# A change to a kernel

A Trainium2 kernel in Tile. Each change is traced through the code before it is run; then its result is given, and at the end why.

## The inputs

From the reference program:

~~~python
kernel_name = 'mk_gnn_resnorm_d2_gnn_r8_4ca959'
~~~

The reference program's inputs, by name, type and shape:

~~~text
x: float32 [1250, 512]
src: int32 [40000]
dst: int32 [40000]
edge_attr_64: float32 [40000, 64]
L0_gnn_ln1_g: float32 [512]
L0_gnn_ln1_b: float32 [512]
L0_gnn_Wl: float32 [512, 512]
L0_gnn_Wr: float32 [512, 512]
L0_gnn_att: float32 [8, 64]
L0_gnn_gat_bias: float32 [512]
L0_gnn_ln2_g: float32 [512]
L0_gnn_ln2_b: float32 [512]
L0_gnn_W1: float32 [512, 2048]
L0_gnn_b1: float32 [2048]
L0_gnn_W2: float32 [2048, 512]
L0_gnn_b2: float32 [512]
L1_gnn_W_e: float32 [64, 512]
L1_gnn_b_e: float32 [512]
L1_gnn_W1: float32 [512, 1024]
L1_gnn_b1: float32 [1024]
L1_gnn_g1: float32 [1024]
L1_gnn_beta1: float32 [1024]
L1_gnn_W2: float32 [1024, 512]
L1_gnn_b2: float32 [512]
L1_gnn_g2: float32 [512]
L1_gnn_beta2: float32 [512]
L1_gnn_eps: float32 []
~~~

## The kernel

This version passes the check below. Parts that the changes do not touch are left out, as marked.

~~~python
from contextlib import ExitStack
import concourse.bass as bass
import concourse.tile as tile
from concourse import mybir
from concourse._compat import with_exitstack
F32 = mybir.dt.float32
BF16 = mybir.dt.bfloat16
I32 = mybir.dt.int32
AF = mybir.ActivationFunctionType
OP = mybir.AluOpType
AX = mybir.AxisListType
PSUM = bass.MemoryType.PSUM
DRAM = bass.MemoryType.DRAM
P = 128
N = 1250
D = 512
# ... lines 17 to 36 left out
def general_path(ctx, tc, x, src, dst, edge_attr, ln1_g, ln1_b, Wl, Wr, att, gat_bias,
# ... lines 38 to 44 left out
    def scatter(table, idx, rows, bound, group, fill):
# ... lines 46 to 50 left out
        after(s, [fill], "the table is filled first")
# ... lines 52 to 65 left out
    const = ctx.enter_context(tc.tile_pool(name="const", bufs=1))
# ... lines 67 to 69 left out
    def row(ap, n, name, pool=const):
# ... lines 71 to 75 left out
    ident = const.tile([P, P], F32, name="ident")
    nc.vector.tensor_scalar(ident, jp, 0.0, None, op0=OP.is_equal)
    identb = const.tile([P, P], BF16, name="identb")
    nc.vector.tensor_copy(identb, ident)
# ... lines 80 to 94 left out
    att_b = row(att, D, "att_b")
    gatb_b = row(gat_bias, D, "gatb_b")
    ln2g_b = row(ln2_g, D, "ln2g_b")
    ln2b_b = row(ln2_b, D, "ln2b_b")
    b2_b = row(b2, D, "b2_b")
    be_b = row(b_e, D, "be_b")
    eps1 = row(eps, 1, "eps1")
    nc.vector.tensor_scalar(eps1, eps1, 1.0, None, op0=OP.add)
    cols = const.tile([P, 52], F32, name="cols")
    with tc.tile_pool(name="colsp", bufs=1) as cp, tc.tile_pool(name="colsq", bufs=1, space=PSUM) as cq:
        rows = cp.tile([52, P], F32, name="rows")
        at = 0
        for v, n in ((b1, 16), (c1, 8), (g1, 8), (beta1, 8), (c2, 4), (g2, 4), (beta2, 4)):
            nc.sync.dma_start(rows[at:at + n, :], v.rearrange("(k p) -> k p", p=P))
            at += n
        pt = cq.tile([P, 52], F32, name="pt")
        nc.tensor.transpose(pt, rows, ident[:52, :52])
# ... lines 112 to 121 left out
    with tc.tile_pool(name="fillp", bufs=1) as fp:
# ... lines 123 to 134 left out
    with ExitStack() as s1:
        wp = s1.enter_context(tc.tile_pool(name="wp", bufs=1))
        np_ = s1.enter_context(tc.tile_pool(name="np", bufs=2))
# ... lines 138 to 141 left out
        ln1g_b = row(ln1_g, D, "ln1g_b", wp)
        ln1b_b = row(ln1_b, D, "ln1b_b", wp)
        sp = s1.enter_context(tc.tile_pool(name="sp", bufs=1))
# ... lines 145 to 162 left out
        for t0 in range(0, ET, TG):
# ... lines 164 to 171 left out
            nc.scalar.copy(cnt[:, :, ts], pc.rearrange("q j l -> q l j"))
# ... lines 173 to 181 left out
        for t0 in range(0, ET, TG):
# ... lines 183 to 185 left out
            nc.scalar.copy(rec[:, :, 0], s_i[:, ts])
            nc.scalar.copy(rec[:, :, 1], d_f[:, ts])
            rank = sw.tile([EP, TG], F32, name="rank")
            for t1 in range(t0, t0 + TG, 4):
                pr = sq.tile([EP, 4, P], F32, name="pr")
                for j in range(4):
                    nc.tensor.transpose(pr[:, j, :EP], d_f[:, t1 + j:t1 + j + 1].to_broadcast([EP, EP]),
                                        ident[:EP, :EP])
                for j in range(4):
                    same = sw.tile([EP, EP], BF16, name="same")
# ... lines 196 to 199 left out
            for t1 in range(t0, t0 + TG, 8):
# ... lines 201 to 204 left out
                nc.scalar.copy(ohT, ph[:, :, :EP])
# ... lines 206 to 221 left out
        for b in range(NB):
# ... lines 223 to 229 left out
            for k in range(KD):
                nc.tensor.transpose(pt[:, k, :pn], h[:pn, k * P:(k + 1) * P], ident[:pn, :pn])
            hT = np_.tile([P, KD, P], F32, name="hT")
            nc.scalar.copy(hT[:, :, :pn], pt[:, :, :pn])
            for w, table in ((wl, xl_t), (wr, xr_t)):
                pm = nq.tile([P, D], F32, name="pm")
                for k in range(KD):
                    nc.tensor.matmul(pm[:pn], hT[:, k, :pn], w[:, k, :], start=(k == 0), stop=(k == KD - 1))
                o = np_.tile([P, D], F32, name="xo", bufs=3)
                nc.scalar.copy(o[:pn], pm[:pn])
# ... lines 240 to 248 left out
    with ExitStack() as s2:
        ip = s2.enter_context(tc.tile_pool(name="ip", bufs=2))
        ep = s2.enter_context(tc.tile_pool(name="ep", bufs=2))
        eq = s2.enter_context(tc.tile_pool(name="eq", bufs=2, space=PSUM))
        IC = 80
        for t0 in range(0, NT, IC):
# ... lines 255 to 259 left out
            if rec_read is None:
# ... lines 261 to 274 left out
        def same_dst(pool, psum, t0, n):
            pb = psum.tile([P, 4, P], F32, name="pb")
            for j in range(n):
                nc.tensor.transpose(pb[:, j, :], dst_f[:, t0 + j:t0 + j + 1].to_broadcast([P, P]), ident)
            S = pool.tile([P, 4, P], F32, name="S")
            nc.vector.tensor_tensor(S[:, :n, :], pb[:, :n, :],
                                    dst_f[:, t0:t0 + n, None].to_broadcast([P, n, P]), op=OP.is_equal)
            return S
        for g0 in range(0, NT, G):
# ... lines 284 to 304 left out
            nc.tensor.transpose(pd[:r], d8[:, :r], ident)
            dT = ep.tile([G * HEADS, P], F32, name="dT")
            nc.scalar.copy(dT[:r], pd[:r])
# ... lines 308 to 312 left out
            nc.tensor.transpose(pe[:r], sc[:, :g, :].rearrange("p t h -> p (t h)"), ident)
# ... lines 314 to 319 left out
            nc.tensor.transpose(pm[:, :r], top[:r], ident[:r, :r])
            mx = ep.tile([P, G, HEADS], F32, name="mx")
            nc.scalar.copy(mx[:, :g, :].rearrange("p t h -> p (t h)"), pm[:, :r])
            nc.vector.tensor_sub(sc[:, :g, :], sc[:, :g, :], mx[:, :g, :])
            nc.scalar.activation(sc[:, :g, :], sc[:, :g, :], AF.Exp)
            for q0 in range(0, g, 4):
                n = min(4, g - q0)
                t0 = g0 + q0
                S = same_dst(ep, eq, t0, n)
# ... lines 329 to 333 left out
                for j in range(n):
                    ps = eq.tile([P, D], F32, name="pnum", bufs=3)
                    nc.tensor.matmul(ps, S[:, j, :], xl[:, q0 + j, :], start=True, stop=True)
                    nc.tensor.matmul(pn_[:, j, :], S[:, j, :], sc[:, q0 + j, :], start=True, stop=True)
                    nc.scalar.copy(put[:, j, 0:D], ps)
                nc.scalar.copy(put[:, :n, D:D + HEADS], pn_[:, :n, :])
                nc.scalar.copy(put[:, :n, D + HEADS:], mx[:, q0:q0 + n, :])
# ... lines 341 to 359 left out
    with ExitStack() as s3:
# ... lines 361 to 375 left out
        for c, m in TC:
            p1 = mq.tile([HEADS, P], F32, name="p1", tag="small")
            nc.tensor.transpose(p1[:, :m], first[:m, c:c + 1].to_broadcast([m, HEADS]), ident[:m, :m])
            nc.vector.tensor_copy(dT[:, c * P:c * P + m], p1[:, :m])
            p2 = mq.tile([HEADS, P], F32, name="p2", tag="small")
            nc.tensor.transpose(p2[:, :m], part[:m, c, D + HEADS:TW], ident[:m, :m])
# ... lines 382 to 395 left out
        for c, m in TC:
            p3 = mq.tile([P, HEADS], F32, name="p3", tag="small")
            nc.tensor.transpose(p3[:m], top[:, c * P:c * P + m], ident[:HEADS, :HEADS])
# ... lines 399 to 404 left out
        nc.scalar.activation(scl, scl, AF.Exp)
# ... lines 406 to 411 left out
        for b in range(NB):
# ... lines 413 to 416 left out
            after(ld, att_puts if att_read is None else [att_read], "all rows are there")
# ... lines 418 to 435 left out
            nc.scalar.activation(w[:pn], w[:pn], AF.Exp)
# ... lines 437 to 454 left out
    with ExitStack() as s3:
        mp = s3.enter_context(tc.tile_pool(name="mp2", bufs=1))
        mw = s3.enter_context(tc.tile_pool(name="mw2", bufs=3))
        hp = s3.enter_context(tc.tile_pool(name="hp", bufs=2))
        hq = s3.enter_context(tc.tile_pool(name="hq", bufs=2, space=PSUM))
# ... lines 460 to 463 left out
        for n0, nn in NCH:
            hT = hp.tile([P, KD, 512], F32, name="hT3", bufs=1)
            blocks = range(n0 // P, (n0 + nn + P - 1) // P)
            for b in blocks:
# ... lines 468 to 474 left out
                for k in range(KD):
                    nc.tensor.transpose(pt[:, k, :pn], h[:pn, k * P:(k + 1) * P], ident[:pn, :pn])
                nc.vector.tensor_copy(hT[:, :, b * P - n0:b * P - n0 + pn], pt[:, :, :pn])
            uT = hp.tile([P, FF // P, 512], F32, name="uT", bufs=1)
            for f in range(FF // P):
                pu = hq.tile([P, 512], F32, name="pu", bufs=3)
                for k in range(KD):
                    nc.tensor.matmul(pu[:, :nn], w1[:, k, f * P:(f + 1) * P], hT[:, k, :nn],
                                     start=(k == 0), stop=(k == KD - 1))
                nc.scalar.activation(uT[:, f, :nn], pu[:, :nn], AF.Gelu, bias=b1_c[:, f:f + 1])
            for b in blocks:
                pn = PN[b]
                o = b * P - n0
                py = hq.tile([P, D], F32, name="py")
                for f in range(FF // P):
                    nc.tensor.matmul(py[:pn], uT[:, f, o:o + pn], w2[:, f, :],
# ... lines 491 to 494 left out
                nc.vector.tensor_add(xv, xv, py[:pn])
# ... lines 496 to 506 left out
    vp = ctx.enter_context(tc.tile_pool(name="vp", bufs=1))
# ... lines 508 to 512 left out
    with ExitStack() as s4:
        fp = s4.enter_context(tc.tile_pool(name="fp", bufs=3))
        fq = s4.enter_context(tc.tile_pool(name="fq", bufs=2, space=PSUM))
# ... lines 516 to 518 left out
        for t0 in range(0, NT, 4):
# ... lines 520 to 528 left out
            for i in range(0, n, 2):
                w = min(2, n - i) * ED
                nc.tensor.transpose(pt[:w, i // 2, :], ea[:, i:i + w // ED, :].rearrange("p t c -> p (t c)"), ident)
                nc.scalar.copy(eaT[:w, i // 2, :], pt[:w, i // 2, :])
            S = same_dst(fp, fq, t0, n)
# ... lines 534 to 540 left out
            for j in range(n):
                ps = fq.tile([P, D], F32, name="ps5")
                nc.tensor.matmul(ps, S[:, j, :], xs[:, j, :], start=True, stop=True)
                if j % 2:
                    nc.vector.tensor_copy(put[:, j, :], ps)
                else:
                    nc.scalar.copy(put[:, j, :], ps)
# ... lines 548 to 551 left out
    with ExitStack() as s5:
        lp = s5.enter_context(tc.tile_pool(name="lp", bufs=1))
# ... lines 554 to 559 left out
        hT = lp.tile([P, KD, N], F32, name="hT5")
        agg_read = None
        for b in range(NB):
# ... lines 563 to 566 left out
            after(ld, agg_puts if agg_read is None else [agg_read], "all rows are there")
# ... lines 568 to 574 left out
            for k in range(KD):
                nc.tensor.transpose(pt[:, k, :pn], h[:pn, k * P:(k + 1) * P], ident[:pn, :pn])
            nc.scalar.copy(hT[:, :, ns], pt[:, :, :pn])
# ... lines 578 to 599 left out
        z1 = layer(hT, KD, v1, 2 * KD, c1_c, g1_c, beta1_c, "z1")
# ... lines 601 to 603 left out
        for b in range(NB):
            pn = PN[b]
            pt = lq.tile([P, D], F32, name="pt7", tag="pt6")
            for k in range(KD):
                nc.tensor.transpose(pt[:pn, k * P:(k + 1) * P], z2[:, k, b * P:b * P + pn], ident)
# ... lines 609 to 620 left out
KO = [sum(KB[:b]) for b in range(NB)]
# ... lines 622 to 625 left out
CX = CH + 1
# ... lines 627 to 630 left out
GN = 20
ORDER = range(NB - 1, -1, -1)
# ... lines 633 to 638 left out
def gnn_kernel(ctx, tc, x, src, dst, edge_attr, ln1_g, ln1_b, Wl, Wr, att, gat_bias,
# ... lines 640 to 662 left out
    const = ctx.enter_context(tc.tile_pool(name="const", bufs=1))
    def row(ap, n, name, pool=const):
# ... lines 665 to 669 left out
    ident = const.tile([P, P], F32, name="ident")
# ... lines 671 to 705 left out
    with ExitStack() as s0:
        kl = s0.enter_context(tc.tile_pool(name="kl", bufs=1))
        hT = kl.tile([P, KD, N], F32, name="hT")
# ... lines 709 to 715 left out
        xn = kl.tile([P, D], F32, name="xn")
# ... lines 717 to 719 left out
        xs = [kl.tile([P, HEADS, CX], F32, name=f"xo{b}") for b in range(NB)]
        t = kl.tile([P, HEADS, CH], F32, name="t")
        kp = s0.enter_context(tc.tile_pool(name="kp", bufs=1))
        kq = s0.enter_context(tc.tile_pool(name="kq", bufs=1, space=PSUM))
        lq = s0.enter_context(tc.tile_pool(name="lq", bufs=2, space=PSUM))
        V, A, T = (inorder(e) for e in (nc.vector, nc.scalar, nc.tensor))
# ... lines 726 to 736 left out
        at = 0
        for v, n in ((b1, 16), (c1, 8), (g1, 8), (beta1, 8), (c2, 4), (g2, 4), (beta2, 4),
                     (ln1_g, 4), (ln1_b, 4), (ln2_g, 4), (ln2_b, 4), (gat_bias, 4)):
            nc.sync.dma_start(rows[at:at + n, :], v.rearrange("(k p) -> k p", p=P))
            at += n
# ... lines 742 to 752 left out
        V.tensor_scalar(ident, jp, 0.0, None, op0=OP.is_equal)
        V.memset(ones, 1.0)
        V.memset(ln_eps, LN_EPS)
        same = kp.tile([P, 2, P], F32, name="same")
# ... lines 757 to 773 left out
        held = kp.tile([P, 1], F32, name="held")
        V.tensor_scalar(held, free, -1.0, 1.0, op0=OP.mult, op1=OP.add)
        past = kp.tile([P, 1], F32, name="past")
        V.tensor_scalar(past, free, float(KB[0]), None, op0=OP.mult)
# ... lines 778 to 780 left out
        V.tensor_scalar(f_d, ident[:EP, :EP], f_f, None, op0=OP.mult)
        pa = kq.tile([P, KD], F32, name="pa", tag="pka")
        T.transpose(pa, att_r, ident[:KD, :KD])
# ... lines 784 to 798 left out
        line = kp.tile([P, NB], I32, name="line")
# ... lines 800 to 835 left out
        def normed(engine, *blocks):
            for b in blocks:
                pn = PN[b]
                if engine is V:
# ... lines 840 to 845 left out
        def turned(n0, nn):
            for k in range(KD):
                pt = lq.tile([P, 512], F32, name="pt1")
                for b in range(n0 // P, (n0 + nn + P - 1) // P):
                    pn = PN[b]
                    T.transpose(pt[:, b * P - n0:b * P - n0 + pn], hn[:pn, b, k * P:(k + 1) * P], ident[:pn, :pn])
                A.activation(hT[:, k, n0:n0 + nn], pt[:, :nn], AF.Identity,
                             scale=cols[:, 52 + k:53 + k], bias=cols[:, 56 + k:57 + k])
        pms = {}
        def product(b):
            pms[b] = pm = lq.tile([P, D], F32, name="pm")
            for k in range(KD):
                T.matmul(pm[:PN[b]], hT[:, k, b * P:b * P + PN[b]], wl[:, k, :], start=(k == 0), stop=(k == KD - 1))
        def taken(b):
            A.copy(xs[b][:PN[b], :, 1:], pms.pop(b)[:PN[b]].rearrange("p (h c) -> p h c", c=CH))
# ... lines 861 to 871 left out
        for k in range(KD):
            pt = lq.tile([P, KD, P], F32, name="pt1")
            for r in range(KD):
                T.transpose(pt[:, r, :], w_in[:, r, k * P:(k + 1) * P], ident)
            A.copy(w_t[:, k, :], pt.rearrange("p r n -> p (r n)"))
        stats(0, 1, 2, 3)
        for r in range(KD):
# ... lines 879 to 883 left out
            A.copy(wl[:, r, :], pm.rearrange("p k n -> p (k n)"))
# ... lines 885 to 894 left out
        T.transpose(pt, rows, ident[:72, :72])
        A.copy(cols, pt)
# ... lines 897 to 905 left out
        taken(0)
# ... lines 907 to 912 left out
        taken(1)
# ... lines 914 to 926 left out
        V.tensor_mul(kd, ident[:, None, :].to_broadcast([P, NB, P]), key[:, :, None].to_broadcast([P, NB, P]))
# ... lines 928 to 940 left out
        taken(2)
# ... lines 942 to 968 left out
        taken(3)
        A.copy(q_b, pq.rearrange("p k n -> p (k n)"))
# ... lines 971 to 977 left out
        taken(4)
        product(5)
        taken(5)
        product(6)
        taken(6)
# ... lines 983 to 1006 left out
        V.scalar_tensor_tensor(sl[:, 0:1], sl[:, 0:1], held, past, op0=OP.mult, op1=OP.add)
# ... lines 1008 to 1012 left out
        V.scalar_tensor_tensor(sl[:, 2:3], sl[:, 2:3], held, sv[:, 2:3], op0=OP.mult, op1=OP.add)
        V.tensor_scalar(v_c, so[:, :, 2], float(N - 1), None, op0=OP.min)
        gather(xn, hn_t, v_c[:, NB - 1:NB])
        V.tensor_tensor(full, so[:, :, 1], most, op=OP.is_gt)
        V.tensor_sub(past, sv[:, 1:2], past)
        V.scalar_tensor_tensor(sl[:, 1:2], past, 0.0, sl[:, 1:2], op0=OP.max, op1=OP.add)
# ... lines 1019 to 1021 left out
        taken(7)
# ... lines 1023 to 1039 left out
        taken(8)
        pt = lq.tile([P, KD, P], F32, name="pt1")
        for k in range(KD):
            T.transpose(pt[:, k, :], xn[:, k * P:(k + 1) * P], ident)
# ... lines 1044 to 1048 left out
        taken(9)
# ... lines 1050 to 1055 left out
        A.copy(rT, pr)
# ... lines 1057 to 1059 left out
        A.copy(nxr9[:, :, 1:], pm.rearrange("p k n -> p (k n)").rearrange("p (h c) -> p h c", c=CH))
        pu_ = lq.tile([P, KD, P], F32, name="pt1")
        for k in range(KD):
            T.transpose(pu_[:, k, :], orders[2][:, k, :], ident)
        A.copy(sgn, q_b.rearrange("p (h c) -> p h c", c=CH)[:, :, LEFT:RIGHT])
        A.copy(undo, pu_)
# ... lines 1066 to 1068 left out
        A.copy(gcols, pg)
    def short_path():
        with ExitStack() as sa:
            fast = sa.enter_context(tc.tile_pool(name="fast", bufs=1))
            fdram = sa.enter_context(tc.tile_pool(name="fdram", bufs=1, space=DRAM))
            xb_t = fdram.tile([N + 1, D], F32, name="xb_t")
            xo_t = fdram.tile([NP, D], F32, name="xo_t")
            eps1 = row(eps, 1, "eps1", fast)
            nc.vector.tensor_scalar(eps1, eps1, 1.0, None, op0=OP.add)
            back = fast.tile([P, P], F32, name="back")
            nc.vector.tensor_scalar(back, jp, float(-V0), None, op0=OP.is_equal)
            lone = fast.tile([P, 1], F32, name="lone")
            nc.vector.tensor_scalar(lone, jp[:, 0:1], float(-VN), -0.1 * BIG, op0=OP.is_le, op1=OP.mult)
            s2 = sa.enter_context(ExitStack())
            early = {}
            with ExitStack() as s1:
                V, A, T = attention(s1, xb_t, xo_t, back, lone, lambda: begin(s2, early))
            second(s2, early, xb_t, xo_t, eps1, back, V, A, T)
    H2 = P // 2
    def attention(s1, xb_t, xo_t, back, lone, follow):
        sg = s1.enter_context(ExitStack())
        gp = sg.enter_context(tc.tile_pool(name="gp", bufs=GB, side="right"))
        ap = s1.enter_context(tc.tile_pool(name="ap", bufs=1))
        sp = s1.enter_context(tc.tile_pool(name="sp", bufs=3))
        bp = s1.enter_context(tc.tile_pool(name="bp", bufs=1))
        aq = s1.enter_context(tc.tile_pool(name="aq", bufs=1, space=PSUM))
        V, A, T, G = (inorder(e) for e in (nc.vector, nc.scalar, nc.tensor, nc.gpsimd))
        def get(rows, table, idx):
            return G.indirect_dma_start(out=rows, out_offset=None, in_=table,
                                        in_offset=bass.IndirectOffsetOnAxis(ap=idx, axis=0))
        def heads(t):
            return t.rearrange("p (h c) -> p h c", c=CH)
        none = bp.tile([1, D], F32, name="none", tag="t")
        V.memset(none, -NEG)
        nc.sync.dma_start(xb_t[N:N + 1, :], none)
        low = ap.tile([P, HEADS], F32, name="low")
        V.memset(low, -0.1 * BIG)
        be_b = row(b_e, D, "be_b", ap)
        b2_1 = ap.tile([1, D], F32, name="b2_1")
        nc.sync.dma_start(b2_1, b2[None, :])
        one = ap.tile([1, P], F32, name="one")
        V.memset(one, 1.0)
        fold = ap.tile([P, H2], F32, name="fold")
        V.tensor_add(fold, ident[:, 0:H2], ident[:, H2:P])
        w1 = ap.tile([P, KD, FF], F32, name="w1")
        w2 = ap.tile([P, FF // P, D], F32, name="w2")
        def load_ffn(ins):
            for k in range(KD):
                after(nc.sync.dma_start(w1[:, k, :], W1[k * P:(k + 1) * P, :]), [ins], "behind the first gathers")
            for f in range(0, FF // P, 4):
                after(nc.sync.dma_start(w2[:, f:f + 4, :], W2[f * P:(f + 4) * P, :].rearrange("(f p) d -> p f d", p=P)),
                      [ins], "behind the first gathers")
        def normed_of(b):
            blk = dict(b=b, xn=bp.tile([P, D], F32, name="xn"))
            get(blk["xn"], hn_t, v_c[:, b:b + 1])
            return blk
        def slots_of(b):
            s_n = ap.tile([P, KB[0]], I32, name="s_n")
            s_f = ap.tile([P, KB[0]], F32, name="s_f")
            get(s_n[:, 0:KB[b]], src_v, w_i[:, b:b + 1])
            for _ in range(3):
# ... lines 1130 to 1135 stand in the diff
            yield "late"
            while held["ps"] == 2:
                yield
                yield "late"
            held["ps"] += 1
        def xr_of(blk):
            yield from place()
            pt = aq.tile([P, KD, P], F32, name="pt1", tag="pu", bufs=4)
            for k in range(KD):
                T.transpose(pt[:, k, :], blk["xn"][:, k * P:(k + 1) * P], ident)
            yield
            xT = bp.tile([P, KD, P], F32, name="xT", tag="t")
            for k in range(KD):
                A.activation(xT[:, k, :], pt[:, k, :], AF.Identity,
                             scale=ncols[:, k:k + 1], bias=ncols[:, KD + k:KD + k + 1])
            held["ps"] -= 1
            yield from place()
            pm = aq.tile([P, D], F32, name="pm", tag="pu", bufs=4)
            for k in range(KD):
                T.matmul(pm, xT[:, k, :], wr[:, k, :], start=(k == 0), stop=(k == KD - 1))
            yield
            blk["nxr"] = nxr = bp.tile([P, HEADS, CX], F32, name="nxr") if blk["b"] % 2 == 0 else nxr9
            A.copy(nxr[:, :, 1:], heads(pm))
            held["ps"] -= 1
            V.memset(nxr[:, :, 0:1], -NEG)
        def wr_order():
            w_t = w1[:, 0, :].rearrange("p (k d) -> p k d", k=KD)
            yield "late"
            pts = []
            for k in range(KD):
                pts.append(aq.tile([P, KD, P], F32, name="pt1", tag="pu", bufs=4))
                for r in range(KD):
                    T.transpose(pts[k][:, r, :], wr[:, r, k * P:(k + 1) * P], ident)
            yield
            for k in range(KD):
                A.copy(w_t[:, k, :], pts[k].rearrange("p r n -> p (r n)"))
            yield "late"
            pms = []
            for r in range(KD):
                pms.append(aq.tile([P, KD, P], F32, name="pm", tag="pu", bufs=4))
                for k in range(KD):
                    T.matmul(pms[r][:, k, :], w_t[:, k, r * P:(r + 1) * P], order[:, k, :], start=True, stop=True)
            yield
# ... lines 1179 to 1191 stand in the diff
            V.scalar_tensor_tensor(rs[:, 1:2], mv[:, 0:1], -1.0, rs[:, 0:1], op0=OP.mult, op1=OP.mult)
# ... lines 1193 to 1200 stand in the diff
                T.transpose(pt[:, k, :], acc[:, k * P:(k + 1) * P], ident)
            yield
            aT = bp.tile([P, KD, P], F32, name="aT")
            for k in range(KD):
                A.activation(aT[:, k, :], pt[:, k, :], AF.Identity, bias=gcols[:, k:k + 1])
            held["ps"] -= 1
            yield
            yield from place()
            px = aq.tile([P, KD, P], F32, name="px", tag="pu", bufs=4)
            for k in range(KD):
                T.matmul(px[:, k, :], aT[:, k, :], undo[:, k, :], start=True, stop=True)
            for _ in range(3):
                yield
            V.tensor_add(acc, px.rearrange("p k n -> p (k n)"), blk["xx"])
            held["ps"] -= 1
            held["head"] = 0
            while held["h"]:
                yield
            held["h"] = 1
            h = bp.tile([P, D], F32, name="h")
            yield from norm(blk["acc"], h)
            y = blk["xx"]
            V.tensor_add(y, y, blk["acc"])
            held["acc"] -= 1
            while held["hT"] == 2:
                yield
            held["hT"] += 1
            yield from place()
            pt = aq.tile([P, KD, P], F32, name="pt2", tag="pu", bufs=4)
            for k in range(KD):
                T.transpose(pt[:, k, :], h[:, k * P:(k + 1) * P], ident)
            held["h"] = 0
            yield
            hT = bp.tile([P, KD, P], F32, name="hT", bufs=2)
            for k in range(KD):
                A.activation(hT[:, k, :], pt[:, k, :], AF.Identity,
                             scale=cols[:, 60 + k:61 + k], bias=cols[:, 64 + k:65 + k])
            held["ps"] -= 1
            ready.append((blk["b"], y, hT))
        def body_of(b, y, hT):
            py = aq.tile([P, D], F32, name="py")
            held["py"] = 1
            nf = FF // P
            pus, uTs = [], []
            T.matmul(py, one, b2_1, start=True, stop=False)
            for f in range(nf + 3):
                if f < nf:
                    pus.append(aq.tile([P, P], F32, name="pu", tag="pu", bufs=4))
                    for k in range(KD):
                        T.matmul(pus[f], w1[:, k, f * P:(f + 1) * P], hT[:, k, :], start=(k == 0), stop=(k == KD - 1))
                if 0 < f <= nf:
                    uTs.append(bp.tile([P, P], F32, name="uT", bufs=4))
                    A.activation(uTs[f - 1], pus[f - 1], AF.Gelu, bias=cols[:, f - 1:f])
                if f == nf:
                    held["hT"] -= 1
                    if not b:
                        A.activation(sp.tile([P, 1], F32, name="none_"), ln_eps, AF.Sqrt)
                if f >= 3:
                    T.matmul(py, uTs[f - 3], w2[:, f - 3, :], start=False, stop=(f == nf + 2))
                yield
            others.append(end_of(b, y, py))
# ... lines 1262 to 1270 stand in the diff
            V.tensor_add(xb, xo, be_b)
            for _ in range(4 if b else 0):
                yield
            s = G.indirect_dma_start(
                out=xb_t, out_offset=bass.IndirectOffsetOnAxis(ap=v_i[:, b:b + 1], axis=0),
                in_=xb, in_offset=None, bounds_check=N - 1, oob_is_err=False)
            tc.declare_no_dep(s.ins, group="xb", reason="rows are unique")
            tc.add_to_no_dep_group("xb", s.ins)
        def step(t):
            got = next(t, 0)
            if got == 0:
                others.remove(t)
            elif got == "late":
                lates.append(t)
        def step_others():
            if done and not held["head"]:
                held["head"] = 1
                others.append(head_of(done.pop(0)))
            for t in list(others):
                step(t)
        def step_lates():
            todo = list(lates)
            lates.clear()
            for t in todo:
                step(t)
        def part():
            if not going and ready and not held["py"]:
                going.append(body_of(*ready.pop(0)))
            if going and next(going[0], 0) == 0:
                going.pop()
        def drain(what, most):
            while held[what] > most:
                step_others()
                part()
                step_lates()
        def scores(g, c):
            c0, cn = g["cuts"][c]
            xg = gp.tile([P, CN, XW], F32, name="xg")
            for j in range(cn):
                at = KO[g["b"]] + g["k0"] + c0 + j
                get(xg[:, j, :], xl_t, src_i[:, at:at + 1])
            z = ap.tile([P, CN, XW], F32, name="z")
            z4, x4 = (t.rearrange("p n (h c) -> p n h c", c=CX)[:, :cn] for t in (z, xg))
            nxr = g["blk"]["nxr"]
            for op, c_, d_ in ((OP.max, 0, RIGHT + 1), (OP.min, RIGHT + 1, CX)):
                V.tensor_tensor(z4[:, :, :, c_:d_], x4[:, :, :, c_:d_],
                                nxr[:, None, :, c_:d_].to_broadcast([P, cn, HEADS, d_ - c_]), op=op)
            zm = z4[:, :, :, LEFT + 1:RIGHT + 1]
            V.tensor_tensor(zm, zm, sgn[:, None, :, :].to_broadcast([P, cn, HEADS, MID]), op=OP.mult)
            V.tensor_reduce(g["S"][:, c0:c0 + cn, :].rearrange("p n h -> p (n h)"),
                            z[:, :cn, :].rearrange("p n (h c) -> p (n h) c", c=CX), axis=AX.X, op=OP.add)
            g["xg"].append(xg)
        def softmax(g):
            n, S, blk = g["n"], g["S"], g["blk"]
            m_old = blk["m"]
            m = sp.tile([P, HEADS], F32, name="m")
            V.tensor_reduce(m, S[:, :n, :].rearrange("p n h -> p h n"), axis=AX.X, op=OP.max)
            V.tensor_tensor(m, m, m_old, op=OP.max)
            V.tensor_copy(S[:, n, :], m_old)
            blk["m"] = m
# ... lines 1331 to 1337 stand in the diff
        def add_up(g, j, i):
# ... lines 1339 to 1355 stand in the diff
                    xv = row_of(g, j)
                    for h in range(HEADS):
                        A.activation(xv[:, h, :], xv[:, h, :], AF.Copy, scale=w[:, j, h:h + 1])
# ... lines 1359 to 1378 stand in the diff
                drain("acc", 2)
                held["acc"] += 1
                blk["den"] = gd
                blk["acc"] = bp.tile([P, D], F32, name="acc", bufs=3)
                ins = A.copy(blk["acc"], pacc)
                if g["b"] == ORDER[0]:
                    load_ffn(ins)
                return
            acc = blk["acc"]
            den = sp.tile([P, HEADS], F32, name="den")
            V.tensor_mul(den, blk["den"], r)
            V.tensor_add(den, den, gd)
            blk["den"] = den
            if not g["last"]:
                V.tensor_mul(heads(acc), heads(acc), r[:, :, None].to_broadcast([P, HEADS, CH]))
                V.tensor_add(acc, acc, pacc)
                return
            rd = sp.tile([P, 2, HEADS], F32, name="rd")
            V.tensor_scalar(rd[:, 0, :], den, 1e-16, None, op0=OP.add)
            V.reciprocal(rd[:, 0, :], rd[:, 0, :])
            V.tensor_mul(rd[:, 1, :], rd[:, 0, :], r)
            if g["b"] == NB - 1:
                V.tensor_mul(heads(acc), heads(acc), r[:, :, None].to_broadcast([P, HEADS, CH]))
                V.tensor_add(acc, acc, pacc)
                pa = aq.tile([P, D], F32, name="pa", tag="pu", bufs=4)
                T.matmul(pa, back, acc, start=True, stop=True)
                pd = aq.tile([P, 2, HEADS], F32, name="pd", tag="pu", bufs=4)
                T.matmul(pd[:, 0, :], back, den, start=True, stop=True)
                T.matmul(pd[:, 1, :], back, blk["m"], start=True, stop=True)
                over["acc"] = ap.tile([P, D], F32, name="oacc")
                A.copy(over["acc"], pa)
                over["den"] = ap.tile([P, HEADS], F32, name="oden")
                A.copy(over["den"], pd[:, 0, :])
                over["m"] = ap.tile([P, HEADS], F32, name="om")
                A.activation(over["m"], pd[:, 1, :], AF.Identity, bias=lone)
                V.tensor_mul(heads(acc), heads(acc), rd[:, 0, :, None].to_broadcast([P, HEADS, CH]))
            else:
                V.tensor_mul(heads(acc), heads(acc), rd[:, 1, :, None].to_broadcast([P, HEADS, CH]))
                t = bp.tile([P, D], F32, name="t")
                V.tensor_mul(heads(t), heads(pacc), rd[:, 0, :, None].to_broadcast([P, HEADS, CH]))
                V.tensor_add(acc, acc, t)
            done.append(blk)
        over = {}
        groups = []
        for b in ORDER:
            cuts = [(0, 20), (20, 16), (36, 8)] if b == 0 else parts(KB[b], GN)
            for k0, n in cuts:
                groups.append(dict(b=b, k0=k0, n=n, first=(k0 == 0), last=(k0 + n == KB[b]), cuts=parts(n, CN), xg=[]))
        groups[0]["cuts"] = [(0, 2)] + [(2 + a, k) for a, k in parts(groups[0]["n"] - 2, CN)]
        blk = dict(b=ORDER[0], nxr=nxr9)
        before = merging = ahead = weighing = None
        for i, g in enumerate(groups):
            if g["first"]:
                if i:
                    blk, ahead = ahead, None
                blk["m"] = low
                if g["b"] == 0:
                    drain("acc", 2)
                    held["acc"] += 1
                    blk.update(over)
            g["blk"] = blk
            g["S"] = sp.tile([P, GN + 1, HEADS], F32, name="S", bufs=2)
            nc_ = len(g["cuts"])
            for c in range(nc_):
                scores(g, c)
                if c == nc_ - 1:
                    softmax(g)
                if c == 0:
                    if not i:
# ... lines 1448 to 1465 stand in the diff
                quota = 4 if ready else 3
                for _ in range(todo):
# ... lines 1468 to 1489 stand in the diff
            part()
            step_lates()
        return V, A, T
    def begin(s2, early):
        er = s2.enter_context(tc.tile_pool(name="er", bufs=1, side="right"))
        early["ep"] = ep = s2.enter_context(tc.tile_pool(name="ep", bufs=2, side="right"))
        early["we"] = we = er.tile([P, 2, D], F32, name="we")
        nc.gpsimd.memset(we, 0.0)
        nc.sync.dma_start(we[0:ED, 0, :], W_e)
        nc.sync.dma_start(we[ED:P, 1, :], W_e)
        early["features"] = [features_of(ep, *u) for u in spans[:2]]
        early["v1"] = v1 = er.tile([P, KD, 2 * D], F32, name="v1")
        nc.sync.dma_start(v1, V1.rearrange("(k p) f -> p k f", p=P))
        early["v2"] = v2 = er.tile([P, 2 * KD, D], F32, name="v2")
        nc.sync.dma_start(v2, V2.rearrange("(k p) d -> p k d", p=P))
    spans = [(b, e0, en) for b in (NB - 1, *range(NB - 1)) for e0, en in parts(KB[b], 28)]
    def features_of(ep, b, e0, en):
        wx = w_i[:, b:b + 1]
        if e0:
            wx = ep.tile([P, 1], I32, name="wx")
            nc.vector.tensor_scalar(wx, w_i[:, b:b + 1], float(e0), None, op0=OP.add)
        ea = ep.tile([P, 28 * ED], F32, name="ea", bufs=3)
        gather(ea[:, :en * ED], edge_attr, wx)
        return ea
    def second(s2, early, xb_t, xo_t, eps1, back, V, A, T):
        vp = s2.enter_context(tc.tile_pool(name="vp", bufs=1))
        v1, v2, we, ep = (early[k] for k in ("v1", "v2", "we", "ep"))
        x_out = vp.tile([P, NB, D], F32, name="x_out")
        hT = vp.tile([P, KD, N], F32, name="hT5")
        z1 = vp.tile([P, 2 * KD, N], F32, name="z1")
        ready = {3: [(0, 512), (1152, N - 1152)], 6: [(512, 384)], 7: [(896, P)], 8: [(1024, P)]}
        order_ = [c for b in sorted(ready) for c in ready[b]]
        st1 = vp.tile([P, 2 * KD, len(order_), 6], F32, name="st1")
        lw = s2.enter_context(tc.tile_pool(name="lw2", bufs=2))
        lq = s2.enter_context(tc.tile_pool(name="lq2", bufs=1, space=PSUM))
        def first_dense(c, pool=None, T=nc.tensor, A=nc.scalar, V=nc.vector):
            n0, nn = c
            i = order_.index(c)
            for f in range(2 * KD):
                pz = (pool or lq).tile([P, 512], F32, name="pz")
                for k in range(KD):
                    T.matmul(pz[:, :nn], v1[:, k, f * P:(f + 1) * P], hT[:, k, n0:n0 + nn],
                             start=(k == 0), stop=(k == KD - 1))
                A.activation(z1[:, f, n0:n0 + nn], pz[:, :nn], AF.Identity, bias=cols[:, 16 + f:17 + f])
                V.bn_stats(st1[:, f, i, :], z1[:, f, n0:n0 + nn])
                yield
        with ExitStack() as s3:
            xp_ = s3.enter_context(tc.tile_pool(name="xsp", bufs=9))
            eq = s3.enter_context(tc.tile_pool(name="eq", bufs=2, space=PSUM))
            hq = s3.enter_context(tc.tile_pool(name="hq", bufs=1, space=PSUM))
            pend = {u: ea for u, ea in zip(spans, early["features"])}
            def turn(b, e0, en, c0, cn, act=nc.scalar):
                at = spans.index((b, e0, en))
                if c0 == 0:
                    for u in spans[at:at + 2]:
                        if u not in pend:
# ... lines 1546 to 1549 left out
                for j in range(0, cn, 2):
                    wd = min(2, cn - j) * ED
                    nc.tensor.transpose(pt[:wd, j // 2, :], ea[:, (c0 + j) * ED:(c0 + j) * ED + wd], ident)
                full = cn // 2
                if full:
                    act.copy(eaT[:, :full, :], pt[:, :full, :])
                if cn % 2:
                    act.copy(eaT[:ED, full, :], pt[:ED, full, :])
                return eaT
            def edges(b, at0, cn, eaT, pd):
                for j in range(0, cn, 2):
# ... lines 1561 to 1575 left out
                    if j % 4 or j + m == cn or b > 6:
                        yield
            def finish(b, pd):
# ... lines 1579 to 1583 left out
                for k in range(KD):
                    nc.tensor.transpose(pt[:, k, :], h[:, k * P:(k + 1) * P], ident)
                nc.scalar.copy(hT[:, :, b * P:b * P + pn], pt[:, :, :pn])
            units = [(b, e0, en, c0, min(8, en - c0)) for b, e0, en in spans for c0 in range(0, en, 8)]
            todo, work = [], None
            eaT = turn(*units[0], A)
            for n, (b, e0, en, c0, cn) in enumerate(units):
                if e0 == 0 and c0 == 0:
# ... lines 1592 to 1598 left out
                for _ in edges(b, KO[b] + e0 + c0, cn, eaT, pd):
                    if work is None and todo:
                        work = first_dense(todo.pop(0))
                    if work is not None and next(work, 0) == 0:
                        work = None
                eaT = ahead
                if e0 + c0 + cn == KB[b]:
# ... lines 1606 to 1611 left out
            for _ in work or ():
                pass
        lp = s2.enter_context(tc.tile_pool(name="lp", bufs=1))
        tq = s2.enter_context(tc.tile_pool(name="tq", bufs=7, space=PSUM))
        for c in todo:
            for _ in first_dense(c, tq, T, A, V):
                pass
# ... lines 1619 to 1645 left out
        def add_back(f, i):
# ... lines 1647 to 1649 left out
            for b in blocks:
                T.transpose(pt[:PN[b], b - n0 // P, :], z2[:, f, b * P:b * P + PN[b]], ident)
# ... lines 1652 to 1700 left out
def kernel(**inputs):
# ... lines 1702 to 1704 left out
    from concourse import mybir as _mybir
    from concourse.bass_utils import run_bass_kernel_spmd as _run
# ... lines 1707 to 1719 left out
~~~

## The check

Each version is built for the chip and then run in the instruction-level simulator with its race detector on. The run must end, and the outputs must be finite and agree with the reference within bounds. A version can fail by a data race, a semaphore race, a deadlock, NaN or inf, wrong values, a read of memory that it has not written, or a refusal by the build. The simulator fills memory that was never written with NaN and refuses most reads of bytes that still belong to an earlier tile. Tile gives a tile its slot at its first write; tiles of one tag take their slots in the order in which the code first writes them, while other ready work may be reordered; a deadlock over slots is found when the kernel is built.

## Change 1, to the kernel above

~~~diff
--- before.py
+++ after.py
@@ -1130,6 +1130,7 @@
                 yield
             to_src(V, s_f[:, 0:KB[b]], s_n[:, 0:KB[b]], b)
         def rows_of(blk):
+            held["xx"] += 1
             blk["xx"] = bp.tile([P, D], F32, name="xx", bufs=3)
             get(blk["xx"], x, v_c[:, blk["b"]:blk["b"] + 1])
         def place():
@@ -1179,13 +1180,14 @@
             for r in range(KD):
                 A.copy(wr[:, r, :], pms[r].rearrange("p k n -> p (k n)"))
         done, ready, going, others, lates = [], [], [], [], []
-        held = dict(acc=0, hT=0, head=0, h=0, ps=0, py=0)
+        held = dict(acc=0, hT=0, head=0, h=0, ps=0, py=0, xx=0)
         def norm(t, o):
             mv = sp.tile([P, 2], F32, name="mv2")
             st = sp.tile([P, 6], F32, name="st2")
             V.bn_stats(st, t)
             V.bn_aggr(mv, st)
             rs = sp.tile([P, 2], F32, name="rs")
+            yield
             A.activation(rs[:, 0:1], mv[:, 1:2], AF.Sqrt, bias=ln_eps)
             yield
             V.reciprocal(rs[:, 0:1], rs[:, 0:1])
@@ -1193,8 +1195,11 @@
             A.activation(o, t, AF.Identity, scale=rs[:, 0:1], bias=rs[:, 1:2])
         def head_of(blk):
             acc = blk["acc"]
-            if "xx" not in blk:
-                rows_of(blk)
+            while "xx" not in blk:
+                if held["xx"] < 3:
+                    rows_of(blk)
+                else:
+                    yield
             yield from place()
             pt = aq.tile([P, KD, P], F32, name="pt3", tag="pu", bufs=4)
             for k in range(KD):
@@ -1262,9 +1267,13 @@
         def end_of(b, y, py):
             yield
             V.tensor_add(y, y, py)
+            xo = bp.tile([P, D], F32, name="xo")
+            rest = norm(y, xo)
+            next(rest)
+            yield
             held["py"] = 0
-            xo = bp.tile([P, D], F32, name="xo")
-            yield from norm(y, xo)
+            yield from rest
+            held["xx"] -= 1
             yield
             nc.sync.dma_start(xo_t[b * P:(b + 1) * P, :], xo)
             xb = order.rearrange("p k n -> p (k n)")
@@ -1331,7 +1340,8 @@
             g["w"] = w = sp.tile([P, GN + 1, HEADS], F32, name="w")
             V.tensor_tensor(S[:, :n + 1, :], S[:, :n + 1, :], m[:, None, :].to_broadcast([P, n + 1, HEADS]),
                             op=OP.subtract)
-            A.activation(w[:, :n + 1, :], S[:, :n + 1, :], AF.Exp)
+        def exp(g):
+            A.activation(g["w"][:, :g["n"] + 1, :], g["S"][:, :g["n"] + 1, :], AF.Exp)
         def row_of(g, j):
             c = [i for i, (c0, cn) in enumerate(g["cuts"]) if c0 <= j < c0 + cn][0]
             return g["xg"][c][:, j - g["cuts"][c][0], :].rearrange("p (h c) -> p h c", c=CX)[:, :, 1:]
@@ -1339,17 +1349,18 @@
             row = row_of(g, j)
             for k in range(2):
                 r = slice(k * H2, k * H2 + H2)
-                T.matmul(heads(g["sums"][i * H2:i * H2 + H2, k, :]), ident[r, r], row[r], start=not g["at"][i],
+                T.matmul(heads(g["sums"][k][i * H2:i * H2 + H2, :]), ident[r, r], row[r], start=not g["at"][i],
                          stop=g["at"][i] == g["rows"][i] - 1)
             g["at"][i] += 1
-        def weigh(g):
+        def weigh(g, past=None):
             w, n = g["w"], g["n"]
             g["gd"] = gd = sp.tile([P, HEADS], F32, name="gd")
             V.tensor_reduce(gd, w[:, :n, :].rearrange("p n h -> p h n"), axis=AX.X, op=OP.add)
-            g["sums"] = aq.tile([P, 2, D], F32, name="sums")
             g["at"], g["rows"] = [0, 0], [sum((cn + 1 - i) // 2 for _, cn in g["cuts"]) for i in range(2)]
             for c, (c0, cn) in enumerate(g["cuts"]):
                 na = 1 if g is groups[-1] else (cn + c % 2) // 2
+                if past:
+                    taken(past, 0)
                 xv = g["xg"][c][:, na:cn, :].rearrange("p n (h c) -> p n h c", c=CX)[:, :, :, 1:]
                 V.tensor_mul(xv, xv, w[:, c0 + na:c0 + cn, :, None].to_broadcast([P, cn - na, HEADS, CH]))
                 for j in range(c0, c0 + na):
@@ -1359,20 +1370,27 @@
                     if g["quota"] > 0:
                         g["quota"] -= 1
                         part()
+                    if past and j == c0:
+                        folded(past, 0)
+                        taken(past, 1)
                 while g["quota"] > 0:
                     g["quota"] -= 1
                     part()
+                if past:
+                    folded(past, 1)
+                    past = None
+                if not c:
+                    g["sums"] = [aq.tile([P, D], F32, name=f"sums{k}") for k in range(2)]
                 for j in range(cn):
                     add_up(g, c0 + j // 2 if j % 2 else c0 + cn - 1 - j // 2, j % 2)
                 yield
-        def taken(g):
-            g["ab"] = [bp.tile([P, D], F32, name="ab0", tag="xn"), bp.tile([P, D], F32, name="ab1")]
-            for k in range(2):
-                A.copy(g["ab"][k], g["sums"][:, k, :])
-        def folded(g):
-            g["pacc"] = pacc = aq.tile([P, D], F32, name="pacc")
-            for k in range(2):
-                T.matmul(pacc[k * H2:k * H2 + H2, :], fold, g["ab"][k], start=True, stop=True)
+        def taken(g, k):
+            g["ab"] = bp.tile([P, D], F32, name="ab")
+            A.copy(g["ab"], g["sums"][k])
+        def folded(g, k):
+            if not k:
+                g["pacc"] = aq.tile([P, D], F32, name="pacc")
+            T.matmul(g["pacc"][k * H2:k * H2 + H2, :], fold, g["ab"], start=True, stop=True)
         def merge(g):
             blk, r, gd, pacc = g["blk"], g["w"][:, g["n"], :], g["gd"], g["pacc"]
             if "acc" not in blk:
@@ -1448,18 +1466,16 @@
                         others.append(wr_order())
                     if g["first"] and g["b"] != ORDER[-1]:
                         others.append(slots_of(g["b"] - 1))
-                    if g is groups[-1]:
+                    if g is groups[-1] and held["xx"] < 3:
                         rows_of(blk)
-                    weighing = weigh(before) if before else None
-                if c == min(1, nc_ - 1) and merging:
+                    weighing = weigh(before, merging) if before else None
+                if c == min(2, nc_ - 1) and merging:
                     merge(merging)
                 if c == 1 and g["first"] and g["b"] != ORDER[-1]:
                     ahead = normed_of(g["b"] - 1)
                 if c == 2 and g["first"] and ahead:
                     others.append(xr_of(ahead))
                 step_others()
-                if c == 0 and merging:
-                    taken(merging)
                 todo = 0
                 if weighing:
                     todo = len(before["cuts"]) - c if c == nc_ - 1 else 1
@@ -1468,22 +1484,22 @@
                     before["quota"] = quota
                     next(weighing, 0)
                     quota = before["quota"]
-                if c == 0 and merging:
-                    folded(merging)
+                if c == nc_ - 1:
+                    exp(g)
                 for _ in range(quota):
                     part()
                 step_lates()
             merging, before = before, g
-        taken(merging)
-        folded(merging)
-        merge(merging)
         before["quota"] = 0
-        for _ in weigh(before):
-            pass
+        for _ in weigh(before, merging):
+            if merging:
+                merge(merging)
+                merging = None
         sg.close()
         follow()
-        taken(before)
-        folded(before)
+        for k in range(2):
+            taken(before, k)
+            folded(before, k)
         merge(before)
         while going or done or ready or others:
             step_others()
~~~

### Trace

1. Hunks in diff order.
 - `rows_of` and the `held` dict: a Python counter `xx` for the three slots of tag `xx`.
 - `norm`: one more `yield` before the Sqrt.
 - `head_of`: loops until `held["xx"] < 3`.
 - `end_of`: `norm` is started by hand, `held["py"] = 0` comes one step later, `xx` is decremented after the norm.
 - `softmax`: Exp moves to `exp(g)`, which writes tag `w` (sp, 3 slots).
 - `add_up`, `weigh`: `sums` [P,2,D] becomes `sums0` and `sums1`, allocated after the previous group's folds.
 - `taken`, `folded`: one half at a time through one `ab` tile; tag `xn` is no longer shared.
 - Group loop: merge moves from c=1 to c=2, `exp(g)` comes at the last cut, the tail is rewritten.

2. PSUM space. Tag `pu` takes 4 slots of 2 KiB, `py` 1, `pacc` 1. Old `sums` was 2×512×4 = 4096 bytes, two banks. New `sums0` and `sums1` are 2048 bytes each. The total is 4+1+1+2 = 8 banks of the 8 in a partition, as the Trainium skill's PSUM page counts them. In SBUF, `ab` replaces `ab1` at 2048 bytes, and `ab0` only borrowed `xn`. No growth.

3. Is the bank use of `add_up` altered? For k=0 the weights come from partitions 0-63 and the output goes to `sums0`; for k=1, from 64-127 to `sums1`. Each bank still receives one row tile, so the row-tile collision of the PSUM page does not arise. For each i the output is 64 partitions, two whole quadrants, and the first matmul there has `start=not g["at"][i]` with at=0. `g["at"][i] += 1` follows both k. The two i groups clear separate quadrants.

4. Are the old sums overwritten before they are copied? On the first trip of `weigh(before, merging)`: `taken(past, 0)` copies `sums0` to `ab`. The j loop scales a row, then at j == c0 issues `folded(past, 0)` and `taken(past, 1)`. After the loop comes `folded(past, 1)`. Only then are the new `sums` tiles created under `if not c:`, and `add_up` writes them. Both reads precede the first new write in program order, so the slot wait points backwards.

5. The single `ab` slot: the order is A copy half 0, T fold 0, A copy half 1, T fold 1. The second copy waits for T fold 0. Could T sit behind something that A owes later? Earlier T work is `part()`, whose `uT` operands come from Gelu activations earlier on A. `fold` is [P,64], the output is 64 partitions at 0 or 64, and `pacc` is created at k=0 and reused at k=1. No cycle.

6. Does the j loop always run at c=0 when `past` is set? `na` is `cn // 2` there, or 1 for the last group. A first cut of 1 would skip fold 0. `parts` and CN are in left-out lines; the only printed special first cut is `(0, 2)`, for `groups[0]`, which has no past and would give na=1. Nothing printed gives a cut of 1 at c=0.

7. Does `merge` at c=2 find `pacc`? At c=0 with more than one cut, `todo` is 1, so `next(weighing, 0)` runs both folds. The merge at c=min(2, nc_-1) comes in a later cut. For nc_=1 it would come first and `pacc` would be missing; the earlier c=min(1, nc_-1) also preceded its own folding at nc_=1, so the version that passes cannot contain such a group with `merging` set. The next `folded` is at the next group's c=0, after this merge has read `pacc`.

8. Slots in sp held longer by the later merge. At group i, merge reads `w` of i-2, while i-1 is live; `w` of i is first written by `exp(g)`, after merge in the same or a later cut. Three slots suffice. For `gd`: `blk["den"]` may be the `gd` of i-3, with i-2 merging and i-1 written at c=0, three again. For `m`, block 9's merge reads `m` of i-2 while i-1 exists and softmax(i) may have written the third.

9. Is `w` read before Exp writes it? `weigh(before)` runs in the next group or the tail, after `exp(g)` at c == nc_-1. `merge` reads two groups later. `S` has two slots; Exp of g is issued before S of g+2 is written. Producer precedes every reader.

10. Can the `xx` counter starve? With three held, the holders are in a head, `ready`, a body or `end_of`. `drain` calls `step_others`, `part` and `step_lates`, so bodies advance and `end_of` decrements. If block 0 takes one early, the others still rotate through two. Decrement follows `yield from rest`, whose last activation is the last printed read of `y`; the new gather then waits only on earlier instructions. `head_of` also loads for block 0 when the early call was skipped. `held` resolves to attention's dict, as in `place`.

11. `end_of`: `next(rest)` runs bn_stats and bn_aggr and stops at the new yield; the next step clears `py` and resumes with Sqrt. The add that reads `py` precedes the clearing. Could a second `end_of` overwrite `xb` before the first scatters it? Old: `py` clears at step 2, scatter at step 8. New: step 3 and step 9, six steps apart in both. The next body needs nf+3 = 19 part calls, at most four per step, about five steps, then four more before its `xb` add. The scatter comes first. `xo` is safe by the same count, and the extra yield keeps at most two norms open against 3 slots of `mv2`, `st2` and `rs`.

12. `pu` slots at the moved merge of block 9: no body exists yet, since `done` gets its first entry there. At most two `place` holders are live, so `pa` and `pd` fit into 4.

13. Tail: `merging` is the second-last group and `before` the last, so `weigh(before, merging)` folds it and the first yield merges it. The xg pool closes after the generator is exhausted; `taken(before, k)` and `folded(before, k)` alternate on `ab` and need only sums. `before` then merges as last, with `acc` already in its block.

14. Weighing: the riskiest new access is the reuse of the sums banks and the single `ab` right after the previous group's folds. It is closed by the creation of `g["sums"]` after `folded(past, 1)` and by the alternating copies and folds. No failure follows from the printed lines; the remaining doubt is the cut sizes from unprinted `parts` and scheduling over slots. The forecast is a pass.

Verdict before the run: it passes the check (chance of passing: 84 in 100).

### Result

The version passed the check.

## Why change 1 passed

A near version deadlocked:

~~~text
DeadlockException: Deadlock detected!
Tile xx_6326 (needed by I-6329, InstDMACopy from kernel.py::679) is waiting for a slot of tag 'xx' (without tag= or offset=, a tile's tag is its name) of pool 'bp' (bufs=3); all of that tag's slots are held by xx_4829, xx_5509, xx_6154.
If the tiles on a line above must be live at the same time, raise bufs= for their tag or give some of them another tag.
  line 1727, in kernel: with _tile.TileContext(nc) as tc:
~~~

From that version to this one:

~~~diff
--- before.py
+++ after.py
@@ -1131,4 +1131,5 @@
             to_src(V, s_f[:, 0:KB[b]], s_n[:, 0:KB[b]], b)
         def rows_of(blk):
+            held["xx"] += 1
             blk["xx"] = bp.tile([P, D], F32, name="xx", bufs=3)
             get(blk["xx"], x, v_c[:, blk["b"]:blk["b"] + 1])
@@ -1180,5 +1181,5 @@
                 A.copy(wr[:, r, :], pms[r].rearrange("p k n -> p (k n)"))
         done, ready, going, others, lates = [], [], [], [], []
-        held = dict(acc=0, hT=0, head=0, h=0, ps=0, py=0)
+        held = dict(acc=0, hT=0, head=0, h=0, ps=0, py=0, xx=0)
         def norm(t, o):
             mv = sp.tile([P, 2], F32, name="mv2")
@@ -1195,6 +1196,9 @@
         def head_of(blk):
             acc = blk["acc"]
-            if "xx" not in blk:
-                rows_of(blk)
+            while "xx" not in blk:
+                if held["xx"] < 3:
+                    rows_of(blk)
+                else:
+                    yield
             yield from place()
             pt = aq.tile([P, KD, P], F32, name="pt3", tag="pu", bufs=4)
@@ -1270,4 +1274,5 @@
             held["py"] = 0
             yield from rest
+            held["xx"] -= 1
             yield
             nc.sync.dma_start(xo_t[b * P:(b + 1) * P, :], xo)
@@ -1462,5 +1467,5 @@
                     if g["first"] and g["b"] != ORDER[-1]:
                         others.append(slots_of(g["b"] - 1))
-                    if g is groups[-1]:
+                    if g is groups[-1] and held["xx"] < 3:
                         rows_of(blk)
                     weighing = weigh(before, merging) if before else None
~~~

The most fragile place is tag `xx`, with `bufs=3`. A slot becomes free only after the last read of its tile, the final `A.activation` of `norm(y, xo)` in `end_of`. `rows_of` adds one to `held["xx"]`; `head_of` and the early load for `groups[-1]` call it only while the count is below 3. `held["xx"] -= 1` follows `yield from rest`, so a fourth gather is always written after the last read of a freed slot.

The near version lacks these lines: `head_of` called `rows_of` at once, and the last group did so whenever it began. Its message shows tile `xx_6326`, needed by `I-6329`, waiting while `xx_4829`, `xx_5509` and `xx_6154` hold all three slots. Likely the fourth gather was written before the oldest holder's closing reads, and those stood behind work that itself needed the gather or followed it on an in-order engine; the message does not name that return path. The rule that slots of one tag are taken in code order comes from the check, the slot count from the code and message.

The new sums banks also hold: `g["sums"]` is created after `folded(past, 1)`.

On a chip. No chip run of this version is shown, and a pass in the simulator leaves that open.

The trace in hindsight. The forecast was right. Step 10 decided it: it placed the decrement after the last read and let `drain` advance the bodies. The closing step ranked the sums banks as riskiest, whereas the near run shows that `xx` was a real deadlock.

Step 11 is false in "The next body needs nf+3 = 19 part calls": the loop yields 19 times with nf = 16, and `others.append(end_of(b, y, py))` runs on the 20th call. At four per step that is still five steps, so its conclusion stands. Its 3, 9 and six recount correctly.

Step 6 rested on the left-out `parts` and CN; step 7 inferred from the passing version that no group with `merging` has one cut. The pass settles both doubts for these inputs.

To carry over. When a change delays the release of a tile whose tag has few slots, count the live tiles at every place that writes a new one, and check that the last read of the oldest is written before that place.
